# A change to a kernel

A Trainium2 kernel in raw Bass. Each change is traced through the code before it is run; then its result is given, and at the end why.

## The inputs

The reference program's inputs, by name, type and shape:

~~~text
L0_attn_x: float32 [16, 512, 128]
L0_attn_W_in: float32 [128, 512]
L0_attn_W_xp: float32 [256, 129]
L0_attn_W_B: float32 [64, 256]
L0_attn_W_C: float32 [64, 256]
L0_attn_W_out: float32 [256, 128]
L0_attn_D: float32 [256]
L0_attn_A_log: float32 []
L0_ffn_Wg: float32 [8, 128]
L0_ffn_ln_scale: float32 [8, 128]
L0_ffn_ln_bias: float32 [8, 128]
L0_ffn_W1: float32 [8, 128, 32]
L0_ffn_b1: float32 [8, 32]
L0_ffn_W2: float32 [8, 32, 128]
L0_ffn_b2: float32 [8, 128]
L1_attn_Wq: float32 [1024, 128]
L1_attn_Wk: float32 [1024, 128]
L1_attn_Wv: float32 [128, 128]
L1_attn_Wdl: float32 [192, 128]
L1_attn_Wdt: float32 [16, 128]
L1_attn_Wout: float32 [128, 128]
L1_attn_A_log: float32 [16]
L1_attn_dt_bias: float32 [16]
L1_attn_Lp: float32 [16, 12]
L1_attn_ln_g: float32 [128]
L1_attn_ln_b: float32 [128]
L1_ffn_wf: float32 [128, 128]
L1_ffn_uf: float32 [128, 128]
L1_ffn_bf: float32 [128]
L1_ffn_wi: float32 [128, 128]
L1_ffn_ui: float32 [128, 128]
L1_ffn_bi: float32 [128]
L1_ffn_wc: float32 [128, 128]
L1_ffn_uc: float32 [128, 128]
L1_ffn_bc: float32 [128]
L1_ffn_wo: float32 [128, 128]
L1_ffn_uo: float32 [128, 128]
L1_ffn_bo: float32 [128]
L1_ffn_in_c: float32 [128]
~~~

## The kernel

This version passes the check below. Parts that the changes do not touch are left out, as marked.

~~~python
import numpy as np
B, T, D = 16, 512, 128
TILES = T // 128
INNER, STATE = 256, 64
E, HID = 8, 32
H, HS, HD = 16, 64, 8
LEVELS = 10
CHUNK = 32
NODES = 32
EPS = 1e-5
BIG = 1e30
def _weight_columns():
    return {
        "Win": 2 * INNER, "wdelta": 2, "Dskip": 2, "A0": 1, "WgT": 32, "W1": E * HID,
        "lns": E, "lnb": E, "b1": 2, "Wout0": 2 * D, "W2": 2 * D, "b2": D,
        "Wvdw": 128 + 160 + 16 + 128, "dtb": H, "A1": H, "lng": D, "lnbias": D,
        "WoutT": D, "gates_c": 3 * D, "gate_b": 3, "uo": D, "bo": D, "c0": 1,
        "WinT": 2 * D, "WxpT": INNER, "WBC": INNER, "Lp": 160, "Wq": H * D // 2, "Wk": H * D // 2,
        "gates_x": 3 * D,
    }
def _const_columns():
    return {
        "ident": 128, "sel6": 128, "sel7": 128, "sel_last": 128, "left": 128, "right": NODES,
        "diag": CHUNK, "own_chunk": 4, "own_head": 4, "sum_heads": CHUNK,
        "alpha_mask": 4 * TILES, "beta_mask": TILES * 5, "rank": E, "expert": E * HID, "b2_part": 3,
    }
def _offsets(columns):
    at, out = 0, {}
    for name, width in columns.items():
        out[name] = (at, width)
        at += width
    return out, at
def build(nc, x, weights, consts, out):
# ... lines 34 to 40 left out
    with ExitStack() as ctx:
        def sb(name, cols, dt=fp32, rows=128):
            return ctx.enter_context(nc.sbuf_tensor(name, [rows, cols], dt))
# ... lines 44 to 50 left out
        def w(name, a=0, b=None, rows=128):
            at, width = wat[name]
            t = W if at < kept else gx
            at -= 0 if at < kept else kept
            return t[0:rows, at + a:at + (width if b is None else b)]
        def k(name, a=0, b=None, rows=128):
            at, width = cat[name]
            return K[0:rows, at + a:at + (width if b is None else b)]
        def tile(t, n, width=128):
            return t[:, n * width:(n + 1) * width]
# ... lines 61 to 64 left out
        Gh = sb("Gh", H * 128, fp32r)
        Gl = sb("Gl", H * 128, fp32r)
        GT = sb("GT", H * 128)
# ... lines 68 to 71 left out
        neg_a1 = sb("neg_a1", H)
# ... lines 73 to 92 left out
        ohT = lgT
        lv = sb("lv", 4 * 128 + 64)
        am = lv[0:32, :]
        mask_b = sb("mask_b", T, bf16, 32)
        oh_b = sb("oh_b", T, bf16, 32)
        x1 = sb("x1", T)
        st1 = sb("st1", TILES * 6)
        mv1 = sb("mv1", TILES * 2)
        sm1 = sb("sm1", 2 * TILES)
        st2 = sb("st2", TILES * 6)
        mv2 = sb("mv2", TILES * 2)
        sm2 = sb("sm2", 2 * TILES)
        skip = sb("skip", T)
        xn1 = sb("xn1", T)
        x1T = sb("x1T", T)
        VDW = 432
        vdw = sb("vdw", TILES * VDW)
        lam = sb("lam", TILES * 160)
        x1Th = sb("x1Th", T, fp32r)
        x1Tl = sb("x1Tl", T, fp32r)
        cgt = sb("cgt", 64)
# ... lines 114 to 120 stand in the diff
        lam_own = sb("lam_own", 64 * 6)
        member = sb("member", NODES)
        left_t = sb("left_t", 128)
        rbit = sb("rbit", 5)
        ones_to = sb("ones_to", 6)
        own_coef = sb("own_coef", 6)
        vp = sb("vp", 2048)
        vbd = sb("vbd", TILES * 512)
        rs = sb("rs", 2048)
        ms = sb("ms", 2048)
        nodes = ms
        yt, ytT, ob = rs[:, 0:T], rs[:, T:2 * T], skip
        tf, ti, tg = ms[:, 0:T], ms[:, T:2 * T], rs[:, 3 * T:4 * T]
        ym = sb("ym", 2 * 512)
        dts = pair[:, 0:10 * 64]
        lvs = sb("lvs", 128)
        cell = sb("cell", T)
        hx_dram = nc.dram_tensor("hx_scratch", (B, 128, T), fp32, kind="Internal").ap()
        res_dram = nc.dram_tensor("res_scratch", (B, 128, T), fp32, kind="Internal").ap()
        res = sb("res", T)
        WQ, WK = w("Wq"), w("Wk")
# ... lines 142 to 145 left out
        end_res = free[7:14] + [tile(vp, n, T) for n in range(4)] + [tile(gx, n, T) for n in range(5, 9)] + [res[:, :]]
        c_out = sp0
        P0 = [psum(f"p0_{n}") for n in range(3)]
        P1 = [psum(f"p1_{n}") for n in range(5)]
        names = """loaded heads_loaded folded basis setup_ps setup_ev setup_done G_ps G_ready Gh_ready Gl_ready
# ... lines 151 to 158 left out
            lev_diff lev_neg e4_ready alpha_steps beta_ready vp_ready r_ps r_copied m_ps m_copied
            gx_ps gx_copied cgrow_ready diff_ready diff_abs decay_ready own_steps lamx_ready nodes_ready nodesT_ready
# ... lines 161 to 164 left out
        R = {n: sem(n) for n in names}
        def later(i, n=0):
            return not (isinstance(i, int) and i == 0 and n == 0)
        def view(ap, spec, **sizes):
            return ap.rearrange(spec, **sizes)
        def spread(ap, shape):
            return ap.broadcast_to(shape)
# ... lines 172 to 183 left out
        def _(sp):
# ... lines 185 to 224 left out
            def after():
# ... lines 226 to 233 left out
                sp.wait_ge(R["r_ps"], 4 * B)
# ... lines 235 to 243 left out
        def _(pe):
            def before():
                pe.wait_ge(R["loaded"], 48)
                for n, half in enumerate(("B", "C")):
                    rows = slice(64 * n, 64 * n + 64)
                    for q in range(2):
                        mm = pe.matmul(P0[n][:, 256 * q:256 * q + 256],
                                       w("WxpT", 128 * q, 128 * q + 128)[rows, :], w("WBC")[rows, :],
                                       start=True, stop=True)
                mm.then_inc(R["setup_ps"], 1)
                for e in range(E):
                    mm = pe.matmul(P1[0][32 * (e % 4):32 * (e % 4) + 32, e // 4:e // 4 + 1],
                                   w("W1", HID * e, HID * e + HID), w("lnb", e, e + 1), start=True, stop=True)
                mm.then_inc(R["setup_ps"], 1)
                for q in range(2):
                    mm = pe.matmul(P1[1][:, 0:128], w("WinT", 128 * q, 128 * q + 128),
                                   spread(w("wdelta", q, q + 1), [128, 128]), start=(q == 0), stop=(q == 1))
                mm.then_inc(R["setup_ps"], 1)
                pe.wait_ge(R["setup_ev"], 2)
                for n in range(2):
                    for q in range(2):
                        mm = pe.matmul(P1[2][:, 256 * n:256 * n + 256], w("WinT", 128 * q, 128 * q + 128),
                                       tile(xi, n, 512)[:, 256 * q:256 * q + 256], start=(q == 0), stop=(q == 1))
                mm.then_inc(R["setup_ps"], 1)
                pe.wait_ge(R["setup_done"], 3)
            def fold_heads(a, b):
                pe.wait_ge(R["heads_loaded"], 16)
                for m in range(a, b):
# ... lines 272 to 274 left out
                    for a in range(4):
                        h = 4 * g + a
                        rows, cols = slice(HS * (h // 8), HS * (h // 8) + HS), slice(D * (h % 8), D * (h % 8) + D)
                        mm = pe.matmul(P1[m % 5][:, 128 * a:128 * a + 128], lhs[rows, cols], rhs[rows, cols],
                                       start=True, stop=True)
                    mm.then_inc(R["G_ps"], 1)
            def turn_x(j):
# ... lines 282 to 286 left out
                for n in range(TILES):
                    mm = pe.transpose(tile(P0[0], n), tile(xn, n), ident)
                mm.then_inc(R["xnT_ps"], 1)
# ... lines 290 to 294 left out
                for n in range(TILES):
                    mm = pe.transpose(tile(P0[1], n), tile(xh, n), ident)
                mm.then_inc(R["xhT_ps"], 1)
# ... lines 298 to 305 left out
            def project(j, bank, free, value, lhs, done):
                pe.wait_ge(R[free], value)
                pe.matmul(P0[bank][:, :], lhs, xnT[:, :], start=True, stop=True).then_inc(R[done], 1)
# ... lines 309 to 334 left out
            def out0(j):
# ... lines 336 to 338 left out
                for n in range(TILES):
                    o, t = tile(P0[2], n), slice(128 * n, 128 * n + 128)
# ... lines 341 to 344 left out
                    mm = pe.matmul(o, oh_b[0:24, t], b2_b[0:24, :], start=False, stop=True)
                mm.then_inc(R["out0_ps"], 1)
            def turn_x1(j):
# ... lines 348 to 352 left out
                for n in range(TILES):
                    mm = pe.transpose(tile(P1[0], n), tile(xn1, n), ident)
                mm.then_inc(R["x1T_ps"], 1)
            def values(j):
                pe.wait_ge(R["x1T_ready"], j + 1)
                for n, free in enumerate(("dlam_ready", "ym_ready", "yt_ready", "x1Th_ready")):
# ... lines 359 to 366 left out
            def heads(i, a, b):
                for h in range(a, b):
                    if h < 4:
                        pe.wait_ge(R["vdw_ready"], 4 * i + h + 1)
                    else:
                        pe.wait_ge(R["gx_copied"], 16 * i + h - 2)
                    if h == 0:
                        pe.wait_ge(R["x1Tl_ready"], i + 1)
                        if not later(i):
                            pe.wait_ge(R["Gl_ready"], 1)
                    pe.matmul(head_bank(h)[:, :], tile(Gl, h), x1Th[:, :], start=True, stop=False)
                    pe.matmul(head_bank(h)[:, :], tile(Gh, h), x1Tl[:, :], start=False, stop=False)
                    pe.matmul(head_bank(h)[:, :], tile(Gh, h), x1Th[:, :], start=False, stop=True).then_inc(R["gx_ps"], 1)
            def running_sums(i):
                pe.wait_ge(R["g_ready"], i + 1)
                g = dts[:, 576:640]
                pe.matmul(P1[2][:, 0:64], upto[:, :], g, start=True, stop=False)
                for n in range(1, TILES):
                    mm = pe.matmul(P1[2][:, H * n:64], spread(ones[:, 0:1], [128, 128]), g[:, 0:64 - H * n],
                                   start=False, stop=(n == TILES - 1))
                mm.then_inc(R["cgT_ps"], 1)
            def left_ends(i):
                pe.wait_ge(R["cgt_ready"], i + 1)
                pe.matmul(P1[2][:, 64:128], k("sel6"), cgt[:, :], start=True, stop=True)
                pe.matmul(P1[2][:, 128:192], k("sel7"), cgt[:, :], start=True, stop=True)
                pe.matmul(P1[2][:, 192:224], k("sel_last"),
                          view(cgt[:, :], "p (a b h) -> p a b h", a=2, b=2)[:, :, 0, :], start=True, stop=True)
                pe.matmul(P1[2][:, 224:240], k("sel_last"), cgt[:, 16:32], start=True, stop=True)\
# ... lines 395 to 413 stand in the diff
                    pe.wait_ge(R["G_ready"], 8)
                for g in range(4):
                    if g == 3:
                        pe.wait_ge(R["m_copied"], 4 * i + 1)
                    bank = P1[(4, 0, 3, 4)[g]]
                    for a in range(4):
                        h = 4 * g + a
                        mm = pe.matmul(bank[:, 120 * a:120 * a + 120], tile(GT, h),
                                       view(rs[:, 0:1920], "p (n c) -> p n c", c=128)[:, :, HD * h:HD * h + HD],
                                       start=True, stop=True)
                    mm.then_inc(R["m_ps"], 1)
            def pair_scores(i, n):
                if n == 0:
                    if later(i):
                        pe.wait_ge(R["ob_ready"], i)
                    pe.wait_ge(R["gx_copied"], 16 * i + 16)
                else:
                    pe.wait_ge(R["w_ready"], 4 * i + n)
                for c in range(4):
                    mm = pe.matmul(P1[1][32 * c:32 * c + 32, :], x1T[:, 128 * n + 32 * c:128 * n + 32 * c + 32],
                                   view(gx[:, :], "p (h t) -> p h t", h=H)[:, :, 128 * n + 32 * c:128 * n + 32 * c + 32],
                                   start=True, stop=True)
                mm.then_inc(R["s_ps"], 1)
            def pair_levels(i, n):
                if n == 0:
                    pe.wait_ge(R["lev_diff"], i + 1)
                    pe.wait_ge(R["nodesT_ready"], i + 1)
                else:
                    pe.wait_ge(R["dlam_ready"], 4 * i + n)
                pe.matmul(P1[2][:, :], k("left"), tile(nodesT, n, 512), start=True, stop=True).then_inc(R["lam_ps"], 1)
            def levels(i, n):
                pe.wait_ge(R["m_copied"], 4 * i + 4)
                if n > 0:
                    pe.wait_ge(R["lev_ready"], 4 * i + n)
                node = lambda a: tile(ms, a)
                bank = P1[0]
                for c in range(2):
                    pe.matmul(bank[64 * c:64 * c + 64, 0:128], x1T[:, 128 * n + 64 * c:128 * n + 64 * c + 64],
                              node(4 * n + c), start=True, stop=True)
                full = [4 * n + 2] + [[], [3], [7], [11, 7]][n]
                for a, m in enumerate(full):
                    mm = pe.matmul(bank[:, 128 * (a + 1):128 * (a + 2)], tile(x1T, n), node(m), start=True, stop=True)
                mm.then_inc(R["lev_ps"], 1)
            def chunk_values(i, n):
                if n > 0:
                    pe.wait_ge(R["ym_ready"], 4 * i + n)
                pe.wait_ge(R["m_copied"], 4 * i + 4)
                pe.wait_ge(R["w_ready"], 4 * i + n + 1)
                pe.wait_ge(R["vbd_ready"], i + 1)
                for g in range(4):
                    at = 512 * n + 128 * g
                    mm = pe.matmul(tile(P1[3], g), pair[:, at:at + 128], vbd[:, at:at + 128], start=True, stop=True)
                mm.then_inc(R["y1_ps"], 1)
            def chunk_sums(i, n):
                if n > 0:
                    pe.wait_ge(R["yt_ready"], 4 * i + n)
                pe.wait_ge(R["ym_ready"], 4 * i + n + 1)
                for c in range(4):
                    mm = pe.matmul(P1[4][32 * c:32 * c + 32, 0:128], k("sum_heads"),
                                   view(tile(ym, n % 2, 512), "p (g c v) -> p g c v", g=4, c=4)[:, :, c, :],
                                   start=True, stop=True)
                mm.then_inc(R["y2_ps"], 1)
            def turn_out(i):
                pe.wait_ge(R["w_ready"], 4 * i + 4)
                pe.wait_ge(R["yt_ready"], 4 * i + 4)
                for n in range(TILES):
                    mm = pe.transpose(tile(P1[1], n), tile(yt, n), ident)
                mm.then_inc(R["ytT_ps"], 1)
            def project_out(i):
                pe.wait_ge(R["ytT_ready"], i + 1)
                for n in range(TILES):
                    mm = pe.matmul(tile(P1[1], n), tile(ytT, n), w("WoutT"), start=True, stop=True)
                mm.then_inc(R["wo_ps"], 1)
# ... lines 487 to 498 left out
            def stages(i, j):
# ... lines 500 to 526 left out
                if i is not None:
                    heads(i, 14, H)
# ... lines 529 to 587 left out
            def cell_out():
                pe.wait_ge(R["c_ready"], B)
                pe.wait_ge(R["tf_ready"], B)
                for n in range(TILES):
                    mm = pe.matmul(tile(P0[0], n), tile(cell, n), w("uo"), start=True, stop=True)
                mm.then_inc(R["cp_ps"], 1)
            schedule(pe, stages, before, lambda: None)
        @block.scalar
        def _(act):
# ... lines 597 to 600 left out
            def before():
# ... lines 602 to 607 left out
                for n in range(2):
                    cp = act.activation(tile(xi, n, 512), P0[n][:, :], ACT.Copy)
                cp.then_inc(R["setup_ev"], 1)
                act.wait_ge(R["setup_ps"], 3)
                act.activation(Mdelta[:, :], P1[1][:, 0:128], ACT.Copy).then_inc(R["setup_ev"], 1)
                act.wait_ge(R["setup_ps"], 4)
                act.activation(MB[:, :], P1[2][:, 0:256], ACT.Copy).then_inc(R["setup_ev"], 1)
                act.activation(MC[:, :], P1[2][:, 256:512], ACT.Copy).then_inc(R["setup_ev"], 1)
# ... lines 616 to 618 left out
            def fold_heads(a, b):
                if a == 0:
                    act.wait_ge(R["heads_loaded"], 16)
                    act.activation(gates_xh[:, :], w("gates_x"), ACT.Copy).then_inc(R["gates_xh_ready"], 1)
                for m in range(a, b):
                    act.wait_ge(R["G_ps"], m + 1)
                    act.activation(tile((pair, GT)[m % 2], m // 2, 512), P1[m % 5][:, :], ACT.Copy, scale=HS ** -0.5)\
                        .then_inc(R["G_ready"], 1)
                if b == 8:
                    act.wait_ge(R["G_ready"], 8)
                    act.activation(Gh[:, :], pair[:, :], ACT.Copy).then_inc(R["Gh_ready"], 1)
# ... lines 630 to 639 left out
            def turned(j):
# ... lines 641 to 643 left out
                act.activation(xnT[:, :], P0[0][:, :], ACT.Copy).then_inc(R["xnT_ready"], 1)
# ... lines 645 to 647 left out
                act.activation(xhT[:, :], P0[1][:, :], ACT.Copy).then_inc(R["xhT_ready"], 1)
# ... lines 649 to 660 left out
            def xi_copy(j):
                if later(j):
                    act.wait_ge(R["yd1_ready"], j)
                for q, bank in ((0, 1), (1, 2)):
                    act.wait_ge(R[f"xi{q}_ps"], j + 1)
                    act.activation(tile(xi, q, T), P0[bank][:, :], ACT.Copy).then_inc(R[f"xi{q}_ready"], 1)
            def gates0(j):
                for q, bank in ((0, 1), (1, 2)):
# ... lines 669 to 671 left out
                    act.activation(tile(th, q, T), P0[bank][:, :], ACT.Tanh, scale=0.5).then_inc(R[f"th{q}_ready"], 1)
# ... lines 673 to 686 left out
            def turned1(i):
# ... lines 688 to 690 left out
                act.activation(x1T[:, :], P1[0][:, :], ACT.Copy).then_inc(R["x1T_ready"], 1)
            def high_part(i):
# ... lines 693 to 695 left out
                act.activation(x1Th[:, :], P1[0][:, :], ACT.Copy).then_inc(R["x1Th_ready"], 1)
            def values(i):
                if later(i):
                    act.wait_ge(R["vbd_ready"], i)
                if later(i):
                    act.wait_ge(R["vp_ready"], i)
                if later(i):
                    act.wait_ge(R["hx_stored"], 16 * i)
                for n in range(TILES):
                    act.wait_ge(R["vdw_ps"], 4 * i + n + 1)
                    act.activation(tile(vdw, n, VDW), P1[(2 + n) % 5][:, 0:VDW], ACT.Copy)\
                        .then_inc(R["vdw_ready"], 1)
            def heads(i, a, b):
                for h in range(a, b):
# ... lines 710 to 713 left out
                    act.activation(tile(gx, h, T), head_bank(h)[:, :], ACT.Copy).then_inc(R["gx_copied"], 1)
# ... lines 715 to 721 left out
            def lam_logs(i):
                if later(i):
                    act.wait_ge(R["nodes_ready"], i)
                if later(i):
                    act.wait_ge(R["alpha_steps"], 2 * i)
                act.wait_ge(R["vdw_ready"], 4 * i + 4)
                act.activation(view(lam[:, :], "p (k c) -> p k c", k=TILES),
                               view(vdw[:, :], "p (k c) -> p k c", k=TILES)[:, :, 128:288], ACT.Abs)\
                    .then_inc(R["lam_steps"], 1)
                act.wait_ge(R["lam_steps"], 3 * i + 1)
                act.activation(lam[:, :], lam[:, :], ACT.Exp, scale=-1.0).then_inc(R["lam_steps"], 1)
                act.wait_ge(R["lam_steps"], 3 * i + 2)
                act.activation(lam[:, :], lam[:, :], ACT.Ln, bias=1.0).then_inc(R["lam_steps"], 1)
            def own_values(i):
                if later(i):
                    act.wait_ge(R["y1_ps"], 4 * i)
                else:
                    act.wait_ge(R["vbd_zero"], 1)
                for c in range(4):
                    p = slice(32 * c, 32 * c + 32)
                    cp = act.activation(view(vbd[p, :], "p (n g c v) -> p n g c v", n=TILES, g=4, c=4)[:, :, :, c],
                                        view(view(vdw[p, :], "p (n c) -> p n c", n=TILES)[:, :, 0:128],
                                             "p n (g v) -> p n g v", g=4), ACT.Copy)
# ... lines 745 to 750 stand in the diff
                    act.wait_ge(R["diff_ready"], 4 * i + n + 1)
                    act.activation(tile(pair, n, 512), tile(pair, n, 512), ACT.Abs).then_inc(R["diff_abs"], 1)
            def pair_decay(i):
                for n in range(TILES):
                    act.wait_ge(R["diff_abs"], 4 * i + n + 1)
                    act.activation(tile(pair, n, 512), tile(pair, n, 512), ACT.Exp, scale=-1.0).then_inc(R["decay_ready"], 1)
            def left_halves(i, a, b):
                if a == 0 and later(i):
                    act.wait_ge(R["m_ps"], 4 * i)
                    act.wait_ge(R["ob_ready"], i)
                    act.wait_ge(R["c_ready"], B if isinstance(i, int) else i)
                for n in range(a, b):
                    cols = 384 if n == 3 else 512
                    act.wait_ge(R["r_ps"], 4 * i + n + 1)
                    act.activation(rs[:, 512 * n:512 * n + cols], P1[(3, 4, 0, 3)[n]][:, 0:cols], ACT.Copy)\
                        .then_inc(R["r_copied"], 1)
            def node_matrices(i):
                act.wait_ge(R["nodesT_ready"], i + 1)
                for g in range(4):
                    act.wait_ge(R["m_ps"], 4 * i + g + 1)
                    src = view(P1[(4, 0, 3, 4)[g]][:, 0:480], "p (a n e) -> p a n e", a=4, e=HD)
                    dst = view(ms[:, 0:1920], "p (n g a e) -> p g a n e", g=4, a=4, e=HD)[:, g]
                    for a in range(4):
                        cp = act.activation(dst[:, a], src[:, a], ACT.Copy)
                    cp.then_inc(R["m_copied"], 1)
            def project_out(i):
                act.wait_ge(R["ytT_ps"], i + 1)
                act.activation(ytT[:, :], P1[1][:, :], ACT.Copy).then_inc(R["ytT_ready"], 1)
            def recurrence(i, n):
                ps, done = (("f_ps", "tf_ready"), ("i_ps", "ti_ready"), ("g_ps", "tg_ready"))[n]
                act.wait_ge(R[ps], i + 1)
                act.activation((tf, ti, tg)[n][:, :], P0[n][:, :], ACT.Tanh, bias=w("gate_b", n, n + 1),
                               scale=(0.5, 0.5, 1.0)[n]).then_inc(R[done], 1)
            def end_tanh(b):
                act.wait_ge(R["end_sum"], b + 1)
                act.activation(end_hx[b], end_hx[b], ACT.Tanh).then_inc(R["end_tanh"], 1)
            def stages(i, j):
                if i is not None:
# ... lines 789 to 828 left out
                if i is not None:
                    heads(i, 14, H)
# ... lines 831 to 863 left out
        def _(dve):
            def before():
                norm0(0)
                second_norm0(0)
                dve.wait_ge(R["loaded"], 48)
                b2 = w("b2", rows=32)
                steps = [0]
                def step(ins):
                    steps[0] += 1
                    ins.then_inc(R["folded"], 1)
                    dve.wait_ge(R["folded"], steps[0])
                part, rest = am[:, 0:128], am[:, 128:256]
                step(dve.memset(am[:, 256:384], 0.0))
                for n in range(3):
                    step(dve.tensor_copy(b2_b[:, :], b2 if n == 0 else rest))
                    step(dve.tensor_copy(part, b2_b[:, :]))
                    step(dve.tensor_tensor(rest, b2 if n == 0 else rest, part, ALU.subtract))
                    step(dve.scalar_tensor_tensor(am[:, 256:384], part, k("b2_part", n, n + 1, 32), am[:, 256:384],
                                                  ALU.mult, ALU.add))
                step(dve.tensor_copy(b2_b[:, :], am[:, 256:384]))
                step(dve.tensor_copy(expert_b[:, :], k("expert", rows=32)))
# ... lines 885 to 890 stand in the diff
                step(dve.tensor_tensor(w1, w1, spread(w("lns").unsqueeze(2), [128, E, HID]), ALU.mult))
                dl = w("Wvdw", 128, 288)
                step(dve.tensor_tensor(dl, dl, w("Lp"), ALU.mult))
                step(dve.tensor_scalar(w("Wout0"), w("Wout0"), 0.5, None, ALU.mult))
                step(dve.tensor_scalar(w("gates_c"), w("gates_c"), 0.5, None, ALU.mult))
                step(dve.tensor_scalar(w("gate_b", 0, 2), w("gate_b", 0, 2), 0.5, None, ALU.mult))
                step(dve.tensor_scalar(cell[:, :], spread(w("c0"), [128, T]), 2.0, None, ALU.mult))
                dve.wait_ge(R["setup_done"], 1)
                step(dve.tensor_scalar(neg_a1[:, :], neg_a1[:, :], -1.0, None, ALU.mult))
                dve.sem_inc(R["setup_done"], 1)
                dve.wait_ge(R["setup_done"], 3)
            def node_vectors():
                steps = [0]
                def step(ins):
                    steps[0] += 1
                    ins.then_inc(R["basis"], 1)
                    dve.wait_ge(R["basis"], steps[0])
                step(dve.transpose(left_t[:, :], k("left")))
                step(dve.tensor_reduce(member[:, :], view(left_t[:, :], "p (c n) -> p n c", c=4), AX.X, ALU.add))
                step(dve.tensor_tensor(member[:, :], member[:, :], k("right"), ALU.add))
                at = 0
                for level in range(5, 0, -1):
                    count = CHUNK >> level
                    step(dve.tensor_reduce(rbit[:, level - 1:level], k("right", at, at + count), AX.X, ALU.add))
                    at += count
                step(dve.memset(ones_to[:, 0:1], 1.0))
                for level in range(1, 6):
                    step(dve.tensor_tensor(ones_to[:, level:level + 1], ones_to[:, level - 1:level],
                                           rbit[:, level - 1:level], ALU.mult))
                step(dve.scalar_tensor_tensor(own_coef[:, 0:5], ones_to[:, 1:6], -2.0, ones_to[:, 0:5], ALU.mult, ALU.add))
                step(dve.tensor_copy(own_coef[:, 5:6], ones_to[:, 5:6]))
                left = view(k("left"), "p (c s) -> p c s", c=4)
                step(dve.scalar_tensor_tensor(left, spread(k("own_chunk").unsqueeze(2), [128, 4, CHUNK]), k("diag", 31, 32),
                                              left, ALU.mult, ALU.add))
# ... lines 925 to 965 left out
            def top1(j):
# ... lines 967 to 973 left out
                dve.tensor_tensor(eq, lg, spread(mx.unsqueeze(2), [32, 16, E]), ALU.is_ge).then_inc(R["top1_steps"], 1)
                dve.wait_ge(R["top1_steps"], 7 * j + 3)
                dve.tensor_tensor(val, eq, spread(k("rank", rows=32).unsqueeze(1), [32, 16, E]), ALU.mult)\
# ... lines 977 to 981 left out
                for r in range(3):
                    last = dve.tensor_tensor(rows[:, :, r], val, spread(mx2.unsqueeze(2), [32, 16, E]), ALU.is_equal)
# ... lines 984 to 992 left out
            def delta(j):
# ... lines 994 to 996 left out
                dve.scalar_tensor_tensor(decay0[:, :], P0[0][:, :], 0.0, sp0[:, :], ALU.max, ALU.add)\
                    .then_inc(R["delta_ready"], 1)
            def scan_inputs(j):
                if later(j):
                    dve.wait_ge(R["out0_ps"], j)
                for q, bank in ((0, 0), (1, 1)):
                    dve.wait_ge(R[f"b{q}_ps"], j + 1)
                    dve.wait_ge(R[f"xi{q}_ready"], j + 1)
                    dve.tensor_tensor(tile(y, q, T), P0[bank][:, :], tile(xi, q, T), ALU.mult)\
                        .then_inc(R[f"bx{q}_ready"], 1)
            def scans(j):
                dve.wait_ge(R["decay0_ready"], j + 1)
                for q in range(2):
                    dve.wait_ge(R[f"bx{q}_ready"], j + 1)
                    dve.tensor_tensor_scan(tile(y, q, T), decay0[:, :], tile(y, q, T), 0.0, ALU.mult, ALU.add)\
                        .then_inc(R[f"h{q}_ready"], 1)
                for q, bank in ((0, 2), (1, 0)):
                    dve.wait_ge(R[f"c{q}_ps"], j + 1)
                    dve.wait_ge(R[f"h{q}_ready"], j + 1)
                    dve.tensor_tensor(tile(y, q, T), P0[bank][:, :], tile(y, q, T), ALU.mult)\
                        .then_inc(R[f"ch{q}_ready"], 1)
            def gate0(j, q):
                dve.wait_ge(R[f"th{q}_ready"], j + 1)
                dve.scalar_tensor_tensor(tile(th, q, T), tile(th, q, T), 1.0, P0[1 + q][:, :], ALU.add, ALU.mult)\
                    .then_inc(R[f"sz{q}_ready"], 1)
                dve.wait_ge(R[f"ch{q}_ready"], j + 1)
                dve.scalar_tensor_tensor(tile(y, q, T), tile(xi, q, T), w("Dskip", q, q + 1), tile(y, q, T),
                                         ALU.mult, ALU.add).then_inc(R[f"yd{q}_ready"], 1)
# ... lines 1025 to 1028 left out
            def sum0(j):
# ... lines 1030 to 1032 left out
                dve.tensor_tensor(x1[:, :], P0[2][:, :], xin[:, :], ALU.add).then_inc(R["x1_ready"], 1)
            def norm1(i):
# ... lines 1035 to 1037 left out
                if later(i):
                    dve.wait_ge(R["skip_ready"], i)
                    dve.wait_ge(R["r_ps"], 4 * i)
                normalise(xn1, x1, mv1, sm1[:, 4:8]).then_inc(R["xn1_ready"], 1)
# ... lines 1042 to 1044 left out
            def gate_inputs(i):
# ... lines 1046 to 1050 left out
                dve.tensor_tensor(heads(c(0)), view(vdw[:, :], "p (k c) -> p k c", k=TILES)[:, :, 288:304],
                                  spread(w("dtb").unsqueeze(1), [128, TILES, H]), ALU.add).then_inc(R["dt_in"], 1)
            def gates1(i):
# ... lines 1054 to 1056 left out
                dve.tensor_scalar(c(4), c(2), 1.0, 1.0, ALU.add, ALU.subtract).then_inc(R["dt_steps"], 1)
                dve.wait_ge(R["dt_act"], 3 * i + 3)
                dve.wait_ge(R["dt_steps"], 6 * i + 1)
                dve.scalar_tensor_tensor(c(5), c(4), 0.0, c(4), ALU.is_equal, ALU.add).then_inc(R["dt_steps"], 1)
                dve.scalar_tensor_tensor(c(6), c(4), 0.0, c(3), ALU.is_equal, ALU.add)
# ... lines 1062 to 1068 left out
                dve.scalar_tensor_tensor(c(8), c(0), 0.0, c(7), ALU.max, ALU.add).then_inc(R["dt_steps"], 1)
                dve.wait_ge(R["dt_steps"], 6 * i + 6)
                dve.tensor_tensor(heads(c(9)), heads(c(8)), spread(neg_a1[:, :].unsqueeze(1), [128, TILES, H]), ALU.mult)\
                    .then_inc(R["g_ready"], 1)
            def lam_sum(i):
                dve.wait_ge(R["lam_steps"], 3 * i + 3)
                l = view(lam[:, :], "p (k c) -> p k c", k=TILES)
                dve.scalar_tensor_tensor(l, view(vdw[:, :], "p (k c) -> p k c", k=TILES)[:, :, 128:288], 0.0, l,
                                         ALU.max, ALU.add).then_inc(R["lam_ready"], 1)
            def fold_own(i):
# ... lines 1079 to 1083 left out
                dve.tensor_tensor(own, spread(l[:, :, 0:1], [128, 64, 6]),
                                  spread(own_coef[:, :].unsqueeze(1), [128, 64, 6]), ALU.mult).then_inc(R["own_steps"], 1)
                dve.tensor_tensor(l[:, :, 1:6], l[:, :, 1:6],
                                  spread(rbit[:, :].unsqueeze(1), [128, 64, 5]), ALU.mult).then_inc(R["own_steps"], 1)
                dve.wait_ge(R["own_steps"], 2 * i + 2)
                dve.tensor_tensor(l[:, :, 1:6], l[:, :, 1:6], own[:, :, 0:5], ALU.add).then_inc(R["lamx_ready"], 1)
            def node_lams(i):
# ... lines 1091 to 1096 left out
                at = 0
                for level in range(5, 0, -1):
                    count = CHUNK >> level
                    dve.tensor_tensor(nd[:, :, at:at + count], spread(l[:, :, level:level + 1], [128, 64, count]),
                                      spread(member[:, at:at + count].unsqueeze(1), [128, 64, count]), ALU.mult)
                    at += count
                dve.tensor_copy(nd[:, :, at:at + 1], own[:, :, 5:6]).then_inc(R["nodes_ready"], 1)
# ... lines 1104 to 1113 left out
            def level_factors(i):
                dve.wait_ge(R["cgc_ps"], i + 1)
                P = P1[2]
                dve.tensor_tensor(view(lev[:, 0:128], "p (a m) -> p a m", a=2), view(P[:, 64:192], "p (a m) -> p a m", a=2),
                                  spread(cgt[:, :].unsqueeze(1), [128, 2, 64]), ALU.subtract)
                dve.tensor_tensor(view(lev[:, 128:192], "p (a b h) -> p a b h", a=2, b=2),
                                  spread(view(P[:, 192:224], "p (a h) -> p a h", a=2).unsqueeze(2), [128, 2, 2, H]),
                                  view(cgt[:, :], "p (a b h) -> p a b h", a=2, b=2), ALU.subtract)
                dve.tensor_tensor(view(lev[:, 192:256], "p (a h) -> p a h", a=TILES),
                                  spread(P[:, 224:240].unsqueeze(1), [128, TILES, H]),
                                  view(cgt[:, :], "p (a h) -> p a h", a=TILES), ALU.subtract).then_inc(R["lev_diff"], 1)
                dve.wait_ge(R["lev_diff"], i + 1)
                dve.scalar_tensor_tensor(lev[:, :], lev[:, :], -1.0, lev[:, :], ALU.mult, ALU.min)\
                    .then_inc(R["lev_neg"], 1)
            def level_weights(i):
                dve.wait_ge(R["lam_ready"], i + 1)
                for n in range(TILES):
                    last = dve.tensor_tensor(view(alpha[:, :], "p (l k h) -> p l k h", l=4, k=TILES)[:, :, n],
                                             view(lam[:, :], "p (k h l) -> p k l h", k=TILES, l=LEVELS)[:, n, 6:10],
                                             spread(view(k("alpha_mask"), "p (l k) -> p l k", l=4)[:, :, n:n + 1], [128, 4, H]),
                                             ALU.mult)
                last.then_inc(R["alpha_steps"], 1)
# ... lines 1136 to 1150 stand in the diff
                    dve.wait_ge(R["y1_ps"], 4 * i)
                dve.transpose(view(pair[:, :], "p (m t) -> p m t", t=CHUNK), spread(cgt[:, :].unsqueeze(2), [128, 64, CHUNK]))\
                    .then_inc(R["cgrow_ready"], 1)
            def pair_weights(i, n):
                dve.wait_ge(R["decay_ready"], 4 * i + n + 1)
                dve.wait_ge(R["lam_ps"], 4 * i + n + 1)
                dve.tensor_tensor(tile(pair, n, 512), tile(pair, n, 512), P1[2][:, :], ALU.mult)\
                    .then_inc(R["dlam_ready"], 1)
                dve.wait_ge(R["s_ps"], 4 * i + n + 1)
                dve.wait_ge(R["dlam_ready"], 4 * i + n + 1)
                dve.tensor_tensor(tile(pair, n, 512), tile(pair, n, 512), P1[1][:, :], ALU.mult)\
                    .then_inc(R["w_ready"], 1)
            def level_sum(i, n):
                dve.wait_ge(R["lev_ps"], 4 * i + n + 1)
                al = view(alpha[:, :], "p (l k h) -> p k l h", l=4, k=TILES)[:, n]
                runs = [[(0, 0, 2)], [(0, 0, 3)], [(0, 0, 2), (2, 3, 1)], [(0, 0, 4)]][n]
                for at, level, count in runs:
                    o = view(lv[:, 128 * at:128 * (at + count)], "p (l h e) -> p l h e", l=count, e=HD)
                    p = view(P1[0][:, 128 * at:128 * (at + count)], "p (l h e) -> p l h e", l=count, e=HD)
                    last = dve.tensor_tensor(o, p, spread(al[:, level:level + count].unsqueeze(3), [128, count, H, HD]),
                                             ALU.mult)
                last.then_inc(R["lev_ready"], 1)
                dve.wait_ge(R["lev_ready"], 4 * i + n + 1)
                count = sum(r[2] for r in runs)
                dve.tensor_reduce(lvs[:, :], view(lv[:, 0:128 * count], "p (l v) -> p v l", l=count), AX.X, ALU.add)\
                    .then_inc(R["levsum_ready"], 1)
            def own_heads(i, n):
# ... lines 1178 to 1180 left out
                dve.tensor_tensor(view(tile(ym, n % 2, 512), "p (m a e) -> p m a e", m=16, a=4),
                                  view(P1[3][:, :], "p (m a e) -> p m a e", m=16, a=4),
                                  spread(k("own_head").unsqueeze(1).unsqueeze(3), [128, 16, 4, HD]), ALU.mult)\
                    .then_inc(R["ym_ready"], 1)
            def tile_sum(i, n):
# ... lines 1186 to 1190 left out
                dve.tensor_tensor(tile(yt, n), lvs[:, :], P1[4][:, 0:128], ALU.add).then_inc(R["yt_ready"], 1)
            def attention_out(i):
                dve.wait_ge(R["wo_ps"], i + 1)
                dve.wait_ge(R["skip_ready"], i + 1)
                dve.tensor_tensor(ob[:, :], P1[1][:, :], skip[:, :], ALU.add).then_inc(R["ob_ready"], 1)
# ... lines 1196 to 1201 left out
            def recurrence(i):
# ... lines 1203 to 1205 left out
                dve.scalar_tensor_tensor(tf[:, :], tf[:, :], 1.0, cell[:, :], ALU.add, ALU.mult)
                dve.wait_ge(R["tg_ready"], i + 1)
                dve.wait_ge(R["ti_ready"], i + 1)
                dve.scalar_tensor_tensor(ti[:, :], ti[:, :], 1.0, tg[:, :], ALU.add, ALU.mult).then_inc(R["ig_ready"], 1)
                dve.wait_ge(R["ig_ready"], i + 1)
                dve.wait_ge(R["g_ps"], i + 1)
                dve.scalar_tensor_tensor(cell[:, :], tf[:, :], 0.5, ti[:, :], ALU.mult, ALU.add).then_inc(R["c_ready"], 1)
            def cell_out():
                dve.wait_ge(R["cp_ps"], 1)
                dve.tensor_tensor(view(c_out[:, :], "p (k d) -> p k d", d=D), view(P0[0][:, :], "p (k d) -> p k d", d=D),
                                  spread(w("bo").unsqueeze(1), [128, TILES, D]), ALU.add).then_inc(R["cp_ready"], 1)
            def end_add(b):
# ... lines 1218 to 1220 left out
                dve.tensor_tensor(end_hx[b], end_hx[b], end_res[b], ALU.add).then_inc(R["end_add"], 1)
# ... lines 1222 to 1301 left out
                    end_add(b)
                norm2(B - 1)
                end_add(B - 1)
            schedule(dve, stages, before, after)
        @block.gpsimd
        def _(pool):
            def residual(j):
                pool.wait_ge(R["x1_ready"], j + 1)
                if later(j):
                    pool.wait_ge(R["res_stored"], 16 * j)
                pool.tensor_tensor(view(res[:, :], "p (k d) -> p k d", d=D), view(x1[:, :], "p (k d) -> p k d", d=D),
                                   spread(w("lnbias").unsqueeze(1), [128, TILES, D]), ALU.add).then_inc(R["res_init"], 1)
            def pair_differences(i):
                pool.wait_ge(R["loaded"], 48)
                pool.wait_ge(R["cgrow_ready"], i + 1)
                for n in range(TILES):
                    pw = view(tile(pair, n, 512), "p (m t) -> p m t", t=CHUNK)
                    pool.tensor_tensor(pw, pw, spread(cgt[:, H * n:H * n + H].unsqueeze(2), [128, H, CHUNK]), ALU.subtract)\
                        .then_inc(R["diff_ready"], 1)
            def level_values(i):
                if later(i):
# ... lines 1323 to 1335 stand in the diff
            def keep_skip(i):
                pool.wait_ge(R["loaded"], 48)
                if later(i):
                    pool.wait_ge(R["ob_ready"], i)
                pool.tensor_copy(skip[:, :], xn1[:, :]).then_inc(R["skip_ready"], 1)
            def finish(i):
                pool.wait_ge(R["n_ready"], i + 1)
                pool.tensor_tensor(view(skip[:, :], "p (k d) -> p k d", d=D), view(skip[:, :], "p (k d) -> p k d", d=D),
                                   spread(w("lng").unsqueeze(1), [128, TILES, D]), ALU.mult).then_inc(R["ng_ready"], 1)
                pool.wait_ge(R["ng_ready"], i + 1)
                pool.tensor_tensor(res[:, :], res[:, :], skip[:, :], ALU.add).then_inc(R["res_ready"], 1)
            def end_sum(b):
                pool.tensor_tensor(end_hx[b], end_hx[b], c_out[:, :], ALU.add).then_inc(R["end_sum"], 1)
            def stages(i, j):
                if i is None:
                    return
                pair_differences(i)
                level_values(i)
                if later(i):
                    finish(i - 1)
                residual(i)
                keep_skip(i)
                if j is None:
                    pool.wait_ge(R["cp_ready"], 1)
                    for group, (a, b) in enumerate(GROUPS):
# ... lines 1361 to 1367 left out
def _pack(columns, parts):
    at, width = _offsets(columns)
    out = np.zeros((128, width), np.float32)
    for name, a in parts.items():
        out[:a.shape[0], at[name][0]:at[name][0] + a.shape[1]] = a
    return out
def _consts():
# ... lines 1375 to 1377 left out
    end6, end7 = 64 * (p // 64) + 31, np.full(128, 63)
    left = np.zeros((128, 128), np.float32)
    right = np.zeros((128, NODES), np.float32)
    at = 0
    for level in range(5, 0, -1):
        size = 1 << level
        for m in range(CHUNK // size):
            inside = (q // size == m)
            first = q % size < size // 2
            right[:, at] = inside & ~first
            for chunk in range(4):
                left[32 * chunk + at, :] = inside & first & (c == chunk)
            at += 1
# ... lines 1391 to 1395 left out
    beta = np.zeros((128, TILES, 5), np.float32)
    beta[:, :, 0] = (p < 32)[:, None]
    beta[:, :, 1] = ((p >= 64) & (p < 96))[:, None]
    beta[:, :, 2] = (p < 64)[:, None]
    beta[:, 0::2, 3] = 1
    beta[:, 0:2, 4] = 1
# ... lines 1402 to 1404 left out
    parts = {
# ... lines 1406 to 1412 left out
        "alpha_mask": alpha.reshape(128, -1), "beta_mask": beta.reshape(128, -1),
# ... lines 1414 to 1417 left out
def kernel(**inputs):
# ... lines 1419 to 1424 left out
    heads = lambda v: _np.concatenate([_columns_of(v[:H * HS // 2], HS), _columns_of(v[H * HS // 2:], HS)], 0)
    w_xp = a["L0_attn_W_xp"]
    parts = {
# ... lines 1428 to 1435 left out
        "Wvdw": _np.concatenate([a["L1_attn_Wv"].T,
                                 a["L1_attn_Wdl"].reshape(H, 12, D)[:, :LEVELS].reshape(-1, D).T,
# ... lines 1438 to 1458 left out
~~~

## The check

Each version is built for the chip and then run in the instruction-level simulator with its race detector on. The run must end, and the outputs must be finite and agree with the reference within bounds. A version can fail by a data race, a semaphore race, a deadlock, NaN or inf, wrong values, a read of memory that it has not written, or a refusal by the build. The simulator fills memory that was never written with NaN and refuses most reads of bytes that still belong to an earlier tile.

## Change 1, to the kernel above

~~~diff
--- before.py
+++ after.py
@@ -114,7 +114,6 @@
         lev = sb("lev", 256)
         e4 = sb("e4", 256)
         alpha = sb("alpha", 256)
-        beta = sb("beta", TILES * 5 * H)
         gx = sb("gx", H * T)
         pair = sb("pair", TILES * 512)
         nodesT = sb("nodesT", TILES * 512)
@@ -395,19 +394,23 @@
                     .then_inc(R["cgc_ps"], 1)
             def left_halves(i):
                 pe.wait_ge(R["vp_ready"], i + 1)
+                low, high = slice(0, 64), slice(64, 128)
                 for n in range(TILES):
                     if n < 3:
                         pe.wait_ge(R["gx_copied"], 16 * i + 14 + n)
                     else:
                         pe.wait_ge(R["r_copied"], 4 * i + 1)
                     bank = P1[(3, 4, 0, 3)[n]]
+                    at = (0, 512, 896, 1280)[n]
+                    pe.matmul(view(bank[:, :], "p (a b c) -> p a b c", a=2, b=2)[:, :, 0, :], tile(xn1, n)[low, :],
+                              view(vp[low, at:at + 256], "p (a c) -> p a c", a=2), start=True, stop=True)
+                    mm = pe.matmul(bank[:, 128:256], tile(xn1, n)[high, :], vp[high, at:at + 128], start=True, stop=True)
+                    if n in (0, 2):
+                        mm = pe.matmul(bank[:, 384:512], tile(xn1, n), vp[:, at + 256:at + 384], start=True, stop=True)
                     if n == 1:
-                        pe.matmul(bank[:, 384:512], tile(xn1, 0), vp[:, 512:640], start=True, stop=False)
-                        pe.matmul(bank[:, 384:512], tile(xn1, 1), vp[:, 1024:1152], start=False, stop=True)
-                    at = (0, 640, 1152, 1664)[n]
-                    cols = 512 if n in (0, 2) else 384
-                    pe.matmul(bank[:, 0:cols], tile(xn1, n), vp[:, at:at + cols], start=True, stop=True)\
-                        .then_inc(R["r_ps"], 1)
+                        pe.matmul(bank[:, 384:512], tile(xn1, 0), vp[:, 384:512], start=True, stop=False)
+                        mm = pe.matmul(bank[:, 384:512], tile(xn1, 1), vp[:, at + 256:at + 384], start=False, stop=True)
+                    mm.then_inc(R["r_ps"], 1)
             def node_matrices(i):
                 pe.wait_ge(R["r_copied"], 4 * i + 4)
                 if not later(i):
@@ -745,6 +748,8 @@
                 cp.then_inc(R["vbd_ready"], 1)
             def level_decay(i):
                 act.wait_ge(R["lev_neg"], i + 1)
+                if later(i):
+                    act.wait_ge(R["vp_ready"], i)
                 act.activation(e4[:, :], lev[:, :], ACT.Exp).then_inc(R["e4_ready"], 1)
             def pair_distance(i):
                 for n in range(TILES):
@@ -885,6 +890,8 @@
                 step(dve.memset(oh[:, :], 0.0))
                 step(dve.memset(ones[:, :], 1.0))
                 step(dve.tensor_tensor_scan(upto[:, :], spread(ones[:, 0:1], [128, 128]), ident, 0.0, ALU.mult, ALU.add))
+                half = k("beta_mask", 0, 1)
+                step(dve.tensor_tensor(half, half, k("beta_mask", 1, 2), ALU.add))
                 dve.wait_ge(R["setup_ps"], 2)
                 step(dve.tensor_tensor(bias_u[:, :], P1[0][:, 0:2], w("b1"), ALU.add))
                 w1 = view(w("W1"), "p (e h) -> p e h", e=E)
@@ -1136,15 +1143,8 @@
                 dve.wait_ge(R["e4_ready"], i + 1)
                 dve.wait_ge(R["alpha_steps"], 2 * i + 1)
                 dve.tensor_tensor(alpha[:, :], alpha[:, :], e4[:, :], ALU.mult).then_inc(R["alpha_steps"], 1)
-                bt = view(beta[:, :], "p (k s h) -> p k s h", k=TILES, s=5)
-                bm = view(k("beta_mask"), "p (k s) -> p k s", k=TILES)
-                e = view(e4[:, :], "p (l k h) -> p k l h", l=4, k=TILES)
-                if later(i):
-                    dve.wait_ge(R["vp_ready"], i)
-                dve.tensor_tensor(bt[:, :, 0:2], spread(e[:, :, 0:1], [128, TILES, 2, H]),
-                                  spread(bm[:, :, 0:2].unsqueeze(3), [128, TILES, 2, H]), ALU.mult)
-                dve.tensor_tensor(bt[:, :, 2:5], e[:, :, 1:4],
-                                  spread(bm[:, :, 2:5].unsqueeze(3), [128, TILES, 3, H]), ALU.mult).then_inc(R["beta_ready"], 1)
+                dve.wait_ge(R["alpha_steps"], 2 * i + 2)
+                dve.tensor_scalar(e4[:, 0:64], e4[:, 0:64], k("beta_mask", 0, 1), None, ALU.mult).then_inc(R["beta_ready"], 1)
             def token_rows(i):
                 dve.wait_ge(R["cgt_ready"], i + 1)
                 if later(i):
@@ -1323,13 +1323,13 @@
                     pool.wait_ge(R["r_ps"], 4 * i)
                 pool.wait_ge(R["beta_ready"], i + 1)
                 at = 0
-                for n, runs in enumerate((((0, 5),), ((0, 3), (4, 1)), ((0, 4),), ((0, 3),))):
+                for n, runs in enumerate((((0, 4),), ((0, 2), (3, 1)), ((0, 3),), ((0, 2),))):
                     v = view(vdw[:, VDW * n:VDW * n + 128], "p (h e) -> p h e", e=HD)
-                    bt = view(beta[:, 80 * n:80 * n + 80], "p (s h) -> p s h", h=H)
-                    for slot, count in runs:
+                    e = view(e4[:, :], "p (l k h) -> p k l h", l=4, k=TILES)[:, n]
+                    for level, count in runs:
                         last = pool.tensor_tensor(view(vp[:, at:at + 128 * count], "p (s h e) -> p s h e", s=count, e=HD),
                                                   spread(v.unsqueeze(1), [128, count, H, HD]),
-                                                  spread(bt[:, slot:slot + count].unsqueeze(3), [128, count, H, HD]),
+                                                  spread(e[:, level:level + count].unsqueeze(3), [128, count, H, HD]),
                                                   ALU.mult)
                         at += 128 * count
                 last.then_inc(R["vp_ready"], 1)
~~~

### Trace

1. The diff, hunk by hunk.
- SBUF buffer `beta` (TILES * 5 * H = 320 fp32 columns, 1280 bytes per partition) is removed.
- PE `left_halves`: one wide matmul per tile becomes a low-row matmul (partitions 0-63), a high-row matmul (64-127), and for n = 0, 2 a full one. It touches banks P1[3], P1[4], P1[0], the new `vp` offsets (0, 512, 896, 1280), and `r_ps`.
- ACT `level_decay`: gains a wait on `vp_ready` before writing `e4`.
- DVE `before`: one more `step`, which adds beta_mask column 1 into column 0 of K.
- DVE `level_weights`: the two beta products and their `vp_ready` wait go. A wait on `alpha_steps` 2i+2 and an in-place scaling of `e4[:, 0:64]` come.
- Pool `level_values`: reads `e4` instead of `beta`, with four levels instead of five slots.

2. Does the packing of `vp` agree between Pool and PE? Pool, n=0: level 0 starts at 0 and count is 4, so levels 0-3 sit at 0, 128, 256, 384; at becomes 512. n=1: levels 0, 1 at 512 and 640, level 3 at 768; at becomes 896. n=2: levels 0, 1, 2 at 896, 1024, 1152; at becomes 1280. n=3: levels 0, 1 at 1280, 1408, ending at 1536. PE uses `(0, 512, 896, 1280)[n]`. For n=0 and 2, `at+256:at+384` is 256:384 and 1152:1280, level 2 both times. For n=1, `vp[:, 384:512]` is level 3 of tile 0, and 768:896 is level 3 of tile 1. All agree, and 1536 is within 2048.

3. Do the masks survive? The old slot 0 was level 0 with p < 32, slot 1 level 0 with 64 <= p < 96, slot 2 level 1 with p < 64. The new low matmul contracts rows 0-63. Its output view `p (a b c)` with [:, :, 0, :] gives columns 0:128 and 256:384, fed by levels 0 and 1. The high matmul puts level 0 of rows 64-127 in 128:256. Level 0 carries the mask `half` = column 0 + column 1 = 1 on 0-31 and 64-95. So slot 0 keeps p < 32, slot 1 keeps 64-95, and slot 2 keeps p < 64 by row selection. `beta[:, 0::2, 3] = 1` was one on every partition for n = 0, 2, and `beta[:, 0:2, 4] = 1` for n = 0, 1. Only those tiles are read for levels 2 and 3, so no mask is lost. The values match.

4. Are all bank columns that ACT copies written? n=0: 0:384 by low and high, 384:512 by the full matmul. n=1: 384:512 by the accumulating pair. n=2 is like n=0. n=3: 0:384, and ACT copies `cols = 384`. The start of each group clears the bits of the bank, not the data. The only two-matmul group, n=1, has no other start between its start=True and start=False, so its sum holds.

5. Is `r_ps` still four per i? Each n ends in one `mm.then_inc`: high for n=3, the full one for n=0, 2, the second of the pair for n=1. The last matmul issued carries it, and the Trainium skill's tensor engine page says matmuls complete in program order even when tiled. ACT therefore copies after all writes, and `sp.wait_ge(R["r_ps"], 4 * B)` keeps its meaning.

6. Could `e4` be overwritten while read? ACT writes it for i, after `vp_ready` >= i, meaning Pool has finished i-1. Pool had waited for `beta_ready` i, which DVE raises after its in-place scaling. The alpha product of i-1 finished before that scaling, because of `alpha_steps` 2i+2. For i=0: the first alpha step gives 1, the product gives 2, and the wait is for 2. For i=1 it is 3, 4, 4; for i=15 it is 31, 32, 32. Alpha reads the unmasked `e4`, as before. Closed by these two waits.

7. Could the new ACT wait close a cycle? `values(i)` on ACT already waits for `vp_ready` >= i, and `level_decay(i)` needs `lev_neg` i+1, which depends on the gates from that same `vdw`. The new wait is already met. The removed DVE wait protected only `beta`.

8. The new setup step: K was loaded (`loaded` 48), the in-place add is [128, 1] in fp32, and `step` waits on `folded` at its own count. The scalar operand is a per-partition fp32 column, legal on DVE. Whether another engine waits on an exact `folded` count is not printed; the printed hand-off is `setup_done`.

9. Are the operands legal? Pool reads `vdw` and `e4`, both SBUF, with partition plus three free dimensions. The low matmul has lhsT [64, 128], rhs [64, 2, 128], output [128, 2, 128], 256 columns in one bank. The high one starts at partition 64 for both operands. Both positions are allowed row starts. The freed 1280 bytes cannot cause a space refusal.

10. What orders the low and high matmuls? Low takes `tile(xn1, n)[low, :]`, row tile 0 of 64 rows; high takes `[high, :]`, row tile 64. Both write all 128 partitions of the same bank: P1[3] for n=0, P1[4] for n=1, P1[0] for n=2, P1[3] for n=3. No `then_inc` or wait stands between them. The Trainium skill's PSUM page says different row tiles may not access one bank at the same time and that software must synchronise them; two such writes of one tiling mode into one bank × quadrant raise a collision even at a few fp32 columns each. The tensor engine page says matmuls in different row groups start about 4 ns apart, so queue order gives completion order only. With 256 columns in the low one, the high one overlaps it. Columns 0:128 and 256:384 against 128:256 do not help, since the conflict goes by bank.

11. Does the kernel's printed code do this elsewhere? In `before`, rows 0-63 write P0[0] and rows 64-127 write P0[1], separate banks. In `fold_heads`, h // 8 is constant over the four heads of one group, so one bank sees one row tile at a time, with reuse five groups later. The new `left_halves` is the first printed place where both row tiles go to one bank with no wait.

12. Weighing: layout, masks, counts and the `e4` hand-off all close. The one fault is the unordered pair of row tiles in one PSUM bank, met at i=0, n=0 in P1[3] and again for every n. What stays uncertain is whether the detector models row tiles or treats the TensorE queue as ordered; in the latter case nothing else found stops the version. The forecast is a PSUM bank conflict reported as a data race.

Verdict before the run: it fails with a data race (chance of passing: 42 in 100).

### Result

The version failed with a data race.

~~~text
PsumBankConflict: PSUM bank conflict (core 0): PE WRITE(p1_3) and the earlier PE WRITE(p1_3) both use PSUM bank 6, partitions 0-31, and nothing orders them: the earlier instruction is PE instruction #176 and engine PE is only synchronized with PE instructions through #170. PSUM collision: two Tensor Engine matmuls from different row tiles (stationary operands at SBUF partitions 0 and 64, tiling mode 64x128) write the same PSUM bank quadrant (partitions 0-127 and 0-127) without ordering. The PE array runs different row tiles of one tiling mode concurrently; on trn2 this is NRT error 1004 (PSUM_COLLISION) at 4 or more fp32 columns per matmul and silently wrong sums at 1-2 columns.
Prior Instruction I-415 :  PE Matmult wait:S[gx_copied]>=14 out=[dt.float32@p1_3_set:[[512, 128], [256, 2], [1, 128]]] in=[dt.float32@vp_set:[[2048, 64], [1, 256]], dt.float32@xn1_set:[[512, 64], [1, 128]]] start_tensor_calc=True stop_tensor_calc=True tile_size=(64, 128) tile_position=(0, 0) 
Current Instruction I-416 :  PE Matmult out=[dt.float32@p1_3_set+128:[[512, 128], [1, 128]]] in=[dt.float32@vp_set+131072:[[2048, 64], [1, 128]], dt.float32@xn1_set+32768:[[512, 64], [1, 128]]] start_tensor_calc=True stop_tensor_calc=True tile_size=(64, 128) tile_position=(64, 0) 
~~~

## Trying a fix

Step 10 found this fault: instructions I-415 and I-416 are the low and high matmuls of `left_halves`, both in `p1_3` at n=0, and PE is synchronised only through #170. The high one must wait for the low one's completion, for every n.

~~~diff
--- before.py
+++ after.py
@@ -147,5 +147,5 @@
         P0 = [psum(f"p0_{n}") for n in range(3)]
         P1 = [psum(f"p1_{n}") for n in range(5)]
-        names = """loaded heads_loaded folded basis setup_ps setup_ev setup_done G_ps G_ready Gh_ready Gl_ready
+        names = """loaded heads_loaded folded basis setup_ps setup_ev setup_done G_ps G_ready Gh_ready Gl_ready left_low_ps
             gates_xh_ready gates_xl_ready
             x_loaded st0_ready mv0_ready ln0_steps r0_ready vr_steps q0_ready rr_ready xn_ready xh_ready
@@ -404,5 +404,7 @@
                     at = (0, 512, 896, 1280)[n]
                     pe.matmul(view(bank[:, :], "p (a b c) -> p a b c", a=2, b=2)[:, :, 0, :], tile(xn1, n)[low, :],
-                              view(vp[low, at:at + 256], "p (a c) -> p a c", a=2), start=True, stop=True)
+                              view(vp[low, at:at + 256], "p (a c) -> p a c", a=2), start=True, stop=True)\
+                        .then_inc(R["left_low_ps"], 1)
+                    pe.wait_ge(R["left_low_ps"], 4 * i + n + 1)
                     mm = pe.matmul(bank[:, 128:256], tile(xn1, n)[high, :], vp[high, at:at + 128], start=True, stop=True)
                     if n in (0, 2):
~~~

Each low matmul raises `left_low_ps` on completion, and the high one waits for 4 * i + n + 1, so the two row tiles never overlap in a bank. The next increment follows that wait in PE order, and no cycle arises. The full matmuls use another tiling mode. Remaining risks are one more semaphore, whose total is not fully printed, and an `e4` hand-off fault at later i that this stop hid. Chance of passing: 87 in 100.

The patched version passed the check.

The pass confirms that the wait on `left_low_ps` at `4 * i + n + 1` orders the two row tiles for all four n, and that neither the added semaphore nor the `e4` hand-off stops the version. The patch cures the fault and keeps all of the change; it gives up the overlap of the low and high matmuls, and later PE work also stands behind the wait. The patched version was not run on a chip.

## Why change 1 failed

The deciding rule stands in the Trainium skill's PSUM page and in the message: different row tiles of one tiling mode may not use one bank × quadrant at once, and software must order them. Before the change, each matmul of `left_halves` took all 128 rows, so no two row tiles met in a bank.

A chip would be harmed: at 256 and 128 columns the measured effect is error 1004 (this kernel on a chip: not run).

The trace in hindsight. Step 10 decided it. Step 2's offsets 512, 896, 1280 and end 1536 hold, as do step 5's four `r_ps` increments and step 6's 2, 4 and 32; the passing run agrees with these.

The message shows the conflict at disjoint columns of `p1_3`, as step 10 expected. Step 7's order of `values` before `level_decay` and step 8's view of `folded` rest partly on left-out lines. The first result settles step 12's doubt: the checker does model row tiles and does not take the TensorE queue as order between two row tiles of one tiling mode. The patched version's pass bears out step 12's view that this was the one fault the check would meet.

To carry over. When a full-row matmul is split into matmuls on different SBUF row ranges, check that no two row tiles of one tiling mode write the same PSUM bank and quadrant without a wait for the earlier one's completion or an explicit drain between them, even at disjoint columns, because issue order on TensorE does not keep them apart.
